# Scan stage: buffer placement in the reused second area and the GpSimd entry waits

A Trainium2 kernel in raw Bass, reviewed for correctness before it was run.

## The reference

~~~python
import numpy as np
import jax
import jax.numpy as jnp
def _softmax(x, axis=-1):
    return jax.nn.softmax(x, axis=axis)
def _gelu(x):
    return jax.nn.gelu(x, approximate=True)
def _silu(x):
    return jax.nn.silu(x)
def _sigmoid(x):
    return jax.nn.sigmoid(x)
def _layernorm(x, axis=-1, eps=1e-05):
    m = jnp.mean(x, axis=axis, keepdims=True)
    v = jnp.var(x, axis=axis, keepdims=True)
    return (x - m) / jnp.sqrt(v + eps)
def _scatter_add(tgt, idx, src, axis=0):
    return tgt.at[idx].add(src)
def _segment_sum(src, seg, n):
    return jax.ops.segment_sum(src, seg, n)
kernel_name = 'mk_macaron_d1_jaxref_r4_d4a4eb'
def setup_inputs(seed: int=0):
    np.random.seed(seed)
    _w = jnp.asarray
    def _L0_attn_setup():
        import jax, jax.numpy as jnp
        import numpy as np
        D_MODEL = 256
        D_STATE = 16
        D_CONV = 4
        EXPAND = 2
        D_INNER = D_MODEL * EXPAND
        def soft_clamp(x, lo, hi, sharp):
            c = (hi + lo) / 2.0
            r = (hi - lo) / 2.0
            return jnp.tanh((x - c) / (r + 1e-08) * sharp) / sharp * r + c
        key = jax.random.key(seed)
        ks = jax.random.split(key, 9)
        B, L = (2, 256)
        x = jax.random.normal(ks[0], (B, L, D_MODEL), jnp.float32)
        norm_w = jnp.ones((D_MODEL,), jnp.float32)
        W_in = jax.random.normal(ks[1], (2 * D_INNER, D_MODEL), jnp.float32) * 0.02
        conv_w = jax.random.normal(ks[2], (D_INNER, 1, D_CONV), jnp.float32) * 0.02
        conv_b = jnp.zeros((D_INNER,), jnp.float32)
        W_dt = jax.random.normal(ks[3], (D_INNER, D_INNER), jnp.float32) * 0.02
        b_dt = jnp.full((D_INNER,), -2.0, jnp.float32)
        W_B = jax.random.normal(ks[4], (D_STATE, D_INNER), jnp.float32) * 0.02
        W_C = jax.random.normal(ks[5], (D_STATE, D_INNER), jnp.float32) * 0.02
        A_log = jax.random.normal(ks[6], (D_INNER, D_STATE), jnp.float32) * 0.1
        D_param = jnp.full((D_INNER,), 0.1, jnp.float32)
        W_out = jax.random.normal(ks[7], (D_MODEL, D_INNER), jnp.float32) * 0.02
        residual_scale = jnp.asarray(0.3, jnp.float32)
        return dict(x=x, norm_w=norm_w, W_in=W_in, conv_w=conv_w, conv_b=conv_b, W_dt=W_dt, b_dt=b_dt, W_B=W_B, W_C=W_C, A_log=A_log, D_param=D_param, W_out=W_out, residual_scale=residual_scale)
    _L0_attn_in = _L0_attn_setup()
    def _L0_ffn_setup():
        import jax, jax.numpy as jnp
        import numpy as np
        def _binarize(w):
            alpha = jax.lax.stop_gradient(jnp.mean(jnp.abs(w), axis=1, keepdims=True))
            bw = alpha * jnp.sign(w)
            return w + jax.lax.stop_gradient(bw - w)
        key = jax.random.key(seed)
        k1, k2, k3, k4, k5 = jax.random.split(key, 5)
        D, H = (256, 1024)
        x = jax.random.normal(k1, (64, 196, D), dtype=jnp.float32)
        w1 = jax.random.normal(k2, (H, D), dtype=jnp.float32) * 0.02
        b1 = jax.random.normal(k3, (H,), dtype=jnp.float32) * 0.02
        w2 = jax.random.normal(k4, (D, H), dtype=jnp.float32) * 0.02
        b2 = jax.random.normal(k5, (D,), dtype=jnp.float32) * 0.02
        return {'x': x, 'w1': w1, 'b1': b1, 'w2': w2, 'b2': b2}
    _L0_ffn_in = _L0_ffn_setup()
    _d = {'L0_attn_x': _L0_attn_in['x'], 'L0_attn_norm_w': _L0_attn_in['norm_w'], 'L0_attn_W_in': _L0_attn_in['W_in'], 'L0_attn_conv_w': _L0_attn_in['conv_w'], 'L0_attn_conv_b': _L0_attn_in['conv_b'], 'L0_attn_W_dt': _L0_attn_in['W_dt'], 'L0_attn_b_dt': _L0_attn_in['b_dt'], 'L0_attn_W_B': _L0_attn_in['W_B'], 'L0_attn_W_C': _L0_attn_in['W_C'], 'L0_attn_A_log': _L0_attn_in['A_log'], 'L0_attn_D_param': _L0_attn_in['D_param'], 'L0_attn_W_out': _L0_attn_in['W_out'], 'L0_attn_residual_scale': _L0_attn_in['residual_scale'], 'L0_ffn_w1': _L0_ffn_in['w1'], 'L0_ffn_b1': _L0_ffn_in['b1'], 'L0_ffn_w2': _L0_ffn_in['w2'], 'L0_ffn_b2': _L0_ffn_in['b2']}
    _x0 = _d['L0_attn_x']
    _d['L0_attn_x'] = jax.random.normal(jax.random.fold_in(jax.random.key(seed), 1), (2, 2048, 256), dtype=_x0.dtype)
    del _x0
    return _d
def reference(L0_attn_x, L0_attn_norm_w, L0_attn_W_in, L0_attn_conv_w, L0_attn_conv_b, L0_attn_W_dt, L0_attn_b_dt, L0_attn_W_B, L0_attn_W_C, L0_attn_A_log, L0_attn_D_param, L0_attn_W_out, L0_attn_residual_scale, L0_ffn_w1, L0_ffn_b1, L0_ffn_w2, L0_ffn_b2):
    def _L0_attn_ref(x, norm_w, W_in, conv_w, conv_b, W_dt, b_dt, W_B, W_C, A_log, D_param, W_out, residual_scale):
        import jax, jax.numpy as jnp
        import numpy as np
        D_MODEL = 256
        D_STATE = 16
        D_CONV = 4
        EXPAND = 2
        D_INNER = D_MODEL * EXPAND
        def soft_clamp(x, lo, hi, sharp):
            c = (hi + lo) / 2.0
            r = (hi - lo) / 2.0
            return jnp.tanh((x - c) / (r + 1e-08) * sharp) / sharp * r + c
        B, L, _ = x.shape
        var = jnp.mean(x * x, axis=-1, keepdims=True)
        xn = x * jax.lax.rsqrt(var + 1e-06) * norm_w
        proj = xn @ W_in.T
        x_branch, gate = (proj[..., :D_INNER], proj[..., D_INNER:])
        xc = jax.lax.conv_general_dilated(jnp.swapaxes(x_branch, 1, 2), conv_w, (1,), [(D_CONV - 1, 0)], dimension_numbers=('NCH', 'OIH', 'NCH'), feature_group_count=D_INNER)
        xc = xc + conv_b[None, :, None]
        xc = jnp.swapaxes(xc, 1, 2)
        xc = xc * jax.nn.sigmoid(xc)
        dt = soft_clamp(jax.nn.softplus(xc @ W_dt.T + b_dt), 0.001, 0.1, 0.5)
        Bp = xc @ W_B.T
        Cp = xc @ W_C.T
        A = -jnp.exp(soft_clamp(A_log, -5.0, 5.0, 0.5))
        dt_A = soft_clamp(dt[..., None] * A[None, None], -8.0, 8.0, 0.5)
        dA = jnp.exp(dt_A)
        dB = dt[..., None] * Bp[:, :, None, :]
        h0 = jnp.zeros((B, D_INNER, D_STATE), jnp.float32)
        def step(h, inp):
            dA_t, dB_t, x_t, C_t, t = inp
            h = h * dA_t + dB_t * x_t[:, :, None]
            nrm = jnp.sqrt(jnp.sum(h * h, axis=(1, 2), keepdims=True))
            fac = jnp.minimum(20.0 / (nrm + 1e-08), 1.0)
            h = jnp.where(t % 10 == 0, h * fac, h)
            y = jnp.einsum('bdn,bn->bd', h, C_t) + D_param * x_t
            return (h, y)
        xs = (jnp.swapaxes(dA, 0, 1), jnp.swapaxes(dB, 0, 1), jnp.swapaxes(xc, 0, 1), jnp.swapaxes(Cp, 0, 1), jnp.arange(L))
        _, ys = jax.lax.scan(step, h0, xs)
        x_ssm = jnp.swapaxes(ys, 0, 1)
        x_out = x_ssm * (gate * jax.nn.sigmoid(gate)) @ W_out.T
        scale = jax.nn.sigmoid(residual_scale) * 0.5
        return x + scale * x_out
    def _L0_ffn_ref(x, w1, b1, w2, b2):
        import jax, jax.numpy as jnp
        import numpy as np
        def _binarize(w):
            alpha = jax.lax.stop_gradient(jnp.mean(jnp.abs(w), axis=1, keepdims=True))
            bw = alpha * jnp.sign(w)
            return w + jax.lax.stop_gradient(bw - w)
        bw1 = _binarize(w1)
        h = jnp.einsum('bsd,hd->bsh', x, bw1) + b1
        h = jax.nn.gelu(h, approximate=False)
        bw2 = _binarize(w2)
        out = jnp.einsum('bsh,dh->bsd', h, bw2) + b2
        return out
    x = L0_attn_x
    x = x + 0.5 * _L0_ffn_ref(_layernorm(x, axis=-1), L0_ffn_w1, L0_ffn_b1, L0_ffn_w2, L0_ffn_b2)
    x = x + _L0_attn_ref(_layernorm(x, axis=-1), L0_attn_norm_w, L0_attn_W_in, L0_attn_conv_w, L0_attn_conv_b, L0_attn_W_dt, L0_attn_b_dt, L0_attn_W_B, L0_attn_W_C, L0_attn_A_log, L0_attn_D_param, L0_attn_W_out, L0_attn_residual_scale)
    x = x + 0.5 * _L0_ffn_ref(_layernorm(x, axis=-1), L0_ffn_w1, L0_ffn_b1, L0_ffn_w2, L0_ffn_b2)
    return x
_drawn_inputs = setup_inputs
def setup_inputs(seed=0):
    import zlib
    import numpy as np
    out = dict(_drawn_inputs(seed))
    spreads = {'L0_attn_norm_w': (1.0, 0.6),
     'L0_attn_conv_b': (0.0, 0.8),
     'L0_attn_b_dt': (-2.0, 0.6),
     'L0_attn_D_param': (0.10000000149011612, 0.6)}
    factors = {'L0_attn_W_in': 8.0,
     'L0_attn_conv_w': 8.0,
     'L0_attn_W_dt': 8.0,
     'L0_attn_W_B': 8.0,
     'L0_attn_W_C': 8.0,
     'L0_attn_A_log': 8.0,
     'L0_attn_W_out': 8.0,
     'L0_ffn_b1': 8.0,
     'L0_ffn_b2': 3.88}
    for name, (base, spread) in spreads.items():
        noise = np.random.default_rng([zlib.crc32(name.encode()), seed]).standard_normal(out[name].shape)
        drawn = base * np.exp(spread * noise) if base else spread * noise
        out[name] = jnp.asarray(drawn.astype(out[name].dtype))
    for name, factor in factors.items():
        out[name] = (out[name] * factor).astype(out[name].dtype)
    return out
~~~

## The kernel before

This version passed the check below.

Parts that the change does not touch are left out, as marked.

~~~python
import math
from collections import namedtuple
from contextlib import ExitStack
import concourse.bass as bass
from concourse import mybir
F32 = mybir.dt.float32
F32R = mybir.dt.float32r
ALU = mybir.AluOpType
ACT = mybir.ActivationFunctionType
AX = mybir.AxisListType
P = 128
B, L, D = 2, 2048, 256
E = 512
N = 16
H = 1024
TAPS = 4
KD, KE, KH = D // P, E // P, H // P
TT = 256
TILES = L // TT
G = B * TT // P
COLS = B * TT
S = 10
W = S + 1
ROWS = KE * B * N
CB = 12
CT = CB * S
BLOCKS = -(-L // S)
CHUNKS = -(-BLOCKS // CB)
LP = ((CHUNKS + 1) * CB + 1) * S + 8
HALF = CT // 2
DT_MID, DT_HALF = (0.1 + 0.001) / 2, (0.1 - 0.001) / 2
A_HALF = 5.0
DTA_HALF = 8.0
SHARP = 0.5
CLAMP = 20.0
FIRST = 80 * 1024
SECOND = 96 * 1024
Pre = namedtuple("Pre", """sync gpsimd tensor scalar vector exp_v log_v tanh_v softplus dt_u store_dt_u order turn_of
    ring_done ring_read sg_out xc_out r_out u_out dt_out bc_out u_ready r_ready x1_ready t2_done t3_done conv_steps xc_ready
    zT_ready yT_ready v_place""")
def pre_stage(nc, dram, w, areas, banks, sem):
    own, first, second = areas
    RING, GF, XT = 4, 4, 3
    LAST = TILES - 1
# ... lines 45 to 54 left out
    zn = first.put("zn", [P, G, D])
    xbuf = second.put("xbuf", [P, KE, B, TAPS - 1 + TT])
    cv = second.put("cv", [P, KE, COLS])
    win = second.put("win", [P, KD, 2 * E])
    zT = second.put("zT", [P, KD, COLS])
    wdt = second.put("wdt", [P, KE, E])
    sg = second.put("sg", [P, KE, COLS])
    xc = second.put("xc", [P, 2, KE, COLS])
    v_place = second.offset
    v = second.put("v", [P, KE, COLS])
    e = second.put("e", [P, KE, COLS])
    dt = second.put("dt", [P, KE, COLS])
    u = second.put("u", [P, KE, COLS])
    bcs = second.put("bcs", [2 * N, COLS])
    wbc = own.put("wbc", [P, KE, 2 * N])
    convw = own.put("convw", [P, KE, TAPS])
# ... lines 71 to 96 left out
    dt_ready, u_ready = sem("dt_ready"), sem("u_ready")
    r_out, sg_out, bc_out, dt_out, u_out = (sem(n) for n in ("r_out", "sg_out", "bc_out", "dt_out", "u_out"))
    x_in = [sem(f"x_in{q}") for q in range(XT)]
    xc_out = [sem(f"xc_out{q}") for q in range(2)]
    order = [("up", i, m) for i in range(2) for m in range(KH)]
    for i in range(TILES):
# ... lines 103 to 111 left out
    CONV = KE * TAPS
# ... lines 113 to 145 left out
    def sync(sp, scan, post):
# ... lines 147 to 180 left out
        for i in range(TILES):
# ... lines 182 to 185 left out
            sp.wait_ge(xc_ready, 2 * (i + 1))
            store(sp, "xc", xc[:, i % 2], xc_out[i % 2], i)
            sp.wait_ge(ring_read, use["gate", i, KE - 1] + 1)
            store(sp, "sg", sg[:], sg_out, i)
            if i >= 1:
                store_dt_u(sp, i - 1)
# ... lines 192 to 337 left out
    def scalar(act, scan, post):
# ... lines 339 to 370 left out
        def silu_xc(i):
            for c in range(2):
                act.wait_ge(conv_steps, CONV * i + (c + 1) * KE * TAPS // 2)
                if i >= 2 and c == 0:
                    act.wait_ge(xc_out[i % 2], 16 * (i // 2))
                    act.wait_ge(u_ready, i - 1)
                act.activation(xc[:, i % 2, 2 * c:2 * c + 2, :], cv[:, 2 * c:2 * c + 2, :],
                               ACT.Silu).then_inc(xc_ready, 1)
        def silu_gate(i):
            if i >= 1:
                act.wait_ge(sg_out, 16 * i)
            for m in range(KE):
                src = held(("gate", i, m))
# ... lines 384 to 432 left out
            if 1 <= i < LAST:
                gelus(i + 1)
            if i + 2 < TILES:
                high_x(i + 2)
            silu_xc(i)
            silu_gate(i)
            if i >= 1:
                exp_v(act, i - 1)
            if i < LAST:
                scale_y(i + 1, 0)
            if i >= 1:
                log_v(act, i - 1)
            if i < LAST:
                scale_y(i + 1, 1)
            if i == LAST:
                scan.tanhs(act, 0, 14, 20)
            if i >= 1:
                tanh_v(act, i - 1)
            if i == 4:
                scan.decay_rates(act)
                post.residual_scale(act)
            if i < LAST:
                add_bias(i)
        scan.tanhs(act, 0, 20, 52)
        copy_bc(LAST)
        scan.tanhs(act, 0, 52, KE * N)
    def vector(dve, scan, post):
        def apply1(i):
            dve.wait_ge(ln1.rstd_ready, i + 1)
            if i >= 1:
                dve.wait_ge(t1_done, KD * i)
            for k in range(G):
                dve.tensor_scalar(xn[:, k, :], xt[:, i % XT, k, :], ln1.mv[:, k, 0:1], ln1.rs[:, k:k + 1],
                                  ALU.subtract, ALU.mult).then_inc(xn_ready, 1)
        def stats1(i):
            dve.wait_ge(x_in[i % XT], 32 * (i // XT + 1))
            if i >= 1:
                dve.wait_ge(xn_ready, G * i)
            ln1.on_dve(dve, xt[:, i % XT], i, 1e-5)
        def low_x(i):
            for k in range(KD):
                dve.wait_ge(hi_ready, KD * i + k + 1)
                dve.tensor_tensor(xT[:, 1, k, :], psT[:, k, :], xT[:, 0, k, :].bitcast(F32),
                                  ALU.subtract).then_inc(lo_ready, 1)
        def split_g(i, m0, m1):
            if i >= 1 and m0 == 0:
                dve.wait_ge(dn_done, KD * i)
            for m in range(m0, m1):
                dve.wait_ge(ring_read, use["up", i, m] + 1)
                dve.tensor_copy(g[:, 0, m, :], gf[:, m % GF, :]).then_inc(split_hi, 1)
                dve.wait_ge(split_hi, KH * i + m + 1)
                dve.tensor_tensor(g[:, 1, m, :], gf[:, m % GF, :], g[:, 0, m, :].bitcast(F32),
                                  ALU.subtract).then_inc(split_lo, 1)
        def residual(i):
            dve.wait_ge(t2_done, i + 1)
            if i >= 1:
                dve.wait_ge(r_ready, G * i)
                dve.wait_ge(zn_ready, G * i)
            dve.tensor_tensor(x1[:], psN[:], xt[:, i % XT], ALU.add).then_inc(x1_ready, 1)
            dve.wait_ge(x1_ready, i + 1)
            if i >= 1:
                dve.wait_ge(ln2_steps, 6 * i)
                dve.wait_ge(rz_ready, i)
            ln2.on_dve(dve, x1, i, 1e-5)
        def apply2(i):
            dve.wait_ge(rz_ready, i + 1)
            if i >= 1:
                dve.wait_ge(t3_done, KD * i)
            for k in range(G):
                dve.tensor_scalar(zn[:, k, :], x1[:, k, :], ln2.mv[:, k, 0:1], rz[:, k:k + 1],
                                  ALU.subtract, ALU.mult).then_inc(zn_ready, 1)
        def convolve(i):
            if i >= 1:
                dve.wait_ge(xc_ready, 2 * i)
            n = CONV * i
            for c0 in range(0, KE, 2):
                for tap in range(TAPS):
                    for c in (c0, c0 + 1):
                        if tap == 0:
                            dve.wait_ge(ring_read, use["x", i, c] + 1)
                        else:
                            dve.wait_ge(conv_steps, n - 1)
                        out = cv[:, c, :].rearrange("p (b t) -> p b t", b=B)
                        src = xbuf[:, c, :, tap:tap + TT]
                        if tap == 0:
                            dve.tensor_scalar(out, src, convw[:, c, 0:1], convb[:, c:c + 1],
                                              ALU.mult, ALU.add).then_inc(conv_steps, 1)
                        else:
                            dve.scalar_tensor_tensor(out=out, in0=src, scalar=convw[:, c, tap:tap + 1],
                                                     in1=out, op0=ALU.mult, op1=ALU.add
                                                     ).then_inc(conv_steps, 1)
                        n += 1
            dve.wait_ge(conv_steps, n)
            dve.tensor_copy(xbuf[:, :, :, 0:TAPS - 1], xbuf[:, :, :, TT:]).then_inc(halo_done, 1)
            dve.wait_ge(halo_done, i + 2)
        def mean_abs(raw, means_of, size):
            dve.tensor_reduce(means_of[:], raw, AX.X, ALU.add, apply_absolute_value=True).then_inc(sums, 1)
            dve.wait_ge(sums, 1 if means_of is w.a1 else 2)
            dve.tensor_scalar(means_of[:], means_of[:], size, None, ALU.mult).then_inc(means, 1)
        def abs_v(i):
            dve.wait_ge(ring_read, use["dt", i, KE - 1] + 1)
            dve.wait_ge(dt_ready, i)
            dve.scalar_tensor_tensor(out=e[:], in0=v[:], scalar=-1.0, in1=v[:], op0=ALU.mult,
                                     op1=ALU.max).then_inc(abs_done, 1)
        def add_bias(i):
            dve.wait_ge(ring_read, use["dt", i, 0])
            dve.wait_ge(th_ready, i)
            for m in range(KE):
                dve.wait_ge(ring_done, use["dt", i, m] + 1)
                dve.tensor_scalar(v[:, m, :], psR[:, use["dt", i, m] % RING, :], bdt[:, m:m + 1], None,
                                  ALU.add).then_inc(ring_read, 1)
        dve.memset(pad[:], 0.0).then_inc(pad_zero, 1)
        dve.memset(xbuf[:, :, :, 0:TAPS - 1], 0.0).then_inc(halo_done, 1)
        dve.memset(dtbias[:], -DT_MID * SHARP / (DT_HALF + 1e-8)).then_inc(set_up, 1)
        dve.memset(ones[:], 1.0).then_inc(set_up, 1)
        stats1(0)
        apply1(0)
        dve.wait_ge(w1n_in, 16)
        mean_abs(w1n, w.a1, 1.0 / D)
        low_x(0)
        stats1(1)
        apply1(1)
        split_g(0, 0, KH)
        dve.wait_ge(w2n_in, 16)
        mean_abs(w2n, w.a2, 0.5 / H)
        dve.wait_ge(b_in, 32)
        dve.tensor_scalar(w.b2[:], w.b2[:], 0.5, None, ALU.mult).then_inc(means, 1)
        low_x(1)
        residual(0)
        split_g(1, 0, KH // 2)
        apply2(0)
        split_g(1, KH // 2, KH)
        dve.wait_ge(p_in, 16 * 7)
        dve.wait_ge(padded, 48)
        for i in range(TILES):
            if i + 2 < TILES:
                stats1(i + 2)
                apply1(i + 2)
            if i == LAST:
                abs_v(i - 1)
            convolve(i)
            if 1 <= i < LAST:
                split_g(i + 1, 0, KH)
            if i + 2 < TILES:
                low_x(i + 2)
            if i >= 1:
                softplus(dve, i - 1)
            if i < LAST:
                residual(i + 1)
            if i >= 1:
                dt_u(dve, i - 1)
            if i < LAST:
                apply2(i + 1)
            if i == 4:
                scan.decay_scale(dve)
                post.residual_steps(dve)
        add_bias(LAST)
        abs_v(LAST)
    return Pre(sync, gpsimd, tensor, scalar, vector, exp_v, log_v, tanh_v, softplus, dt_u, store_dt_u, order, use,
               ring_done, ring_read, sg_out, xc_out, r_out, u_out, dt_out, bc_out, u_ready, r_ready, x1_ready, t2_done,
               t3_done, conv_steps, xc_ready, zT_ready, yT_ready, v_place)
NB = BLOCKS
UNITS = NB * B
PAIRS = -(-NB // 2)
NCH = KE * N
HB = CB // 2
HALVES = -(-NB // HB)
RING = 4
DB = 16
GR = NCH // DB
FB = NB - (NB // DB) * DB
DCHUNKS = 1 + NB // DB
AHEAD = 4
DRING = 6
Scan = namedtuple("Scan", """sync gpsimd tensor scalar vector load_first tanhs decay_rates decay_scale
    decay_ready y_out y_copied y_summed inp_ready""")
def chunk_of(j):
    return (0, j) if j < FB else (1 + (j - FB) // DB, (j - FB) % DB)
def blocks_of(c):
    return FB if c == 0 else DB
def first_of(c):
    return 0 if c == 0 else FB + (c - 1) * DB
def scan_stage(nc, dram, w, areas, banks, sem, pre):
    own, first, second = areas
    dtc = own.put("dtc", [P, 2, KE * B, DB * S])
    uc = [own.put(f"uc{k}", [P, KE * B, HALF]) for k in range(2)]
    bc = [own.put(f"bc{q}", [P, 2, B, N, S]) for q in range(RING)]
    a16 = own.put("a16", [P, NCH])
    ones = own.put("sc_ones", [P, P])
    sq = own.put("sc_sq", [P, B, NCH])
    ss = own.put("sc_ss", [P, B])
    nq = own.put("nq", [P, B])
    qs = own.put("qs", [P, B])
    rc = own.put("rc", [P, B])
    u0 = own.put("u0", [P, KE * B, 2])
    b0 = own.put("b0", [P, B, N, 2])
    tb = first.put("tb", [P, DB, DB, B, GR, S])
    decay = second.put("decay", [P, DRING, NCH * W])
    h = second.put("h", [P, 2, B, NCH, W])
    hc = second.put("hc", [P, 2, ROWS, 2 * S])
    second.part(pre.v_place - second.offset)
    yc = second.put("yc", [P, 2, KE * B, CT])
    psI = [banks[:, 0:2].rearrange("p k c -> p (k c)"), banks[:, 6:8].rearrange("p k c -> p (k c)")]
    psU = banks[:, 2:4]
    psQ, psY = banks[:, 4], banks[:, 5]
    a_in, s_in, blk_out, consts = sem("a_in"), sem("s_in"), sem("blk_out"), sem("s_consts")
    dt_in = [sem(f"dt_in{q}") for q in range(2)]
    u_in = [sem(f"u_in{q}") for q in range(2)]
    bc_in = [sem(f"bc_in{q}") for q in range(RING)]
    zeroed, a_steps, tanh_done, decay_ready = (sem(n) for n in ("s_zeroed", "a_steps", "tanh_done", "decay_ready"))
    u_moved, inp_ready, carry_ready, h_ready = (sem(n) for n in ("u_moved", "inp_ready", "carry_ready", "h_ready"))
    sq_ready, sum_ready, q_copied, q_held = (sem(n) for n in ("sq_ready", "sum_ready", "q_copied", "q_held"))
    norm_ready, hc_ready, y_summed, y_copied = (sem(n) for n in ("norm_ready", "hc_ready", "y_summed", "y_copied"))
    y_out = [sem(f"y_out{q}") for q in range(2)]
    def inp(m):
        return psI[m % B][:, 0:NCH * W].rearrange("p (r e) -> p r e", e=W)
    def state(m):
        return h[:, (m // B) % 2, m % B]
    def tanh_rows(c, r):
        k, i = r // GR, r % GR
        held = tb[:, 0:blocks_of(c), k] if c % 2 == 0 else tb[:, k, 0:blocks_of(c)]
        return held[:, :, :, i, :]
    def tanh_block(j, b):
        c, k = chunk_of(j)
        return tb[:, k, :, b] if c % 2 == 0 else tb[:, :, k, b]
    def tile_of(t):
        return min(t // TT, TILES - 1)
    def relayout(sp, c):
        sp.wait_ge(pre.bc_out, 16 * (tile_of((c + 1) * CT) + 1))
        for q in range(2):
            for b in range(B):
                sp.dma_start(
                    dram["blk"][c * CB:(c + 1) * CB, q, b, :, :].rearrange("k n t -> n k t"),
                    dram["bc"][q * N:(q + 1) * N, b, c * CT + 1 - q:c * CT + 1 - q + CT]
                    .rearrange("n (k t) -> n k t", t=S)).then_inc(blk_out, 16)
    def load_dt(sp, c):
        t0, n = first_of(c) * S + 1, blocks_of(c) * S
        sp.wait_ge(pre.dt_out, 16 * (tile_of(t0 + n - 1) + 1))
        sp.dma_start(dtc[:, c % 2, :, 0:n], dram["dt"][:, :, t0:t0 + n]).then_inc(dt_in[c % 2], 16)
    def load_u(sp, g):
        sp.wait_ge(pre.u_out, 16 * (tile_of((g + 1) * HALF) + 1))
        sp.dma_start(uc[g % 2][:], dram["u"][:, :, g * HALF + 1:g * HALF + 1 + HALF]
                     ).then_inc(u_in[g % 2], 16)
    def load_bc(sp, j):
        sp.dma_start(bc[j % RING][:], dram["blk"][j:j + 1].rearrange("o q b n t -> o (q b n t)")
                     .broadcast_to([P, 2 * B * N * S])).then_inc(bc_in[j % RING], 16)
    def load_first(sp):
        sp.dma_start(a16[:], dram["alog"]).then_inc(a_in, 16)
        load_dt(sp, 0)
        relayout(sp, 0)
        load_u(sp, 0)
        load_u(sp, 1)
        load_dt(sp, 1)
        sp.dma_start(u0[:], dram["u"][:, :, 0:2]).then_inc(s_in, 16)
        for b in range(B):
            sp.dma_start(b0[:, b], dram["bc"][0:N, b:b + 1, 0:2].rearrange("n b t -> b n t")
                         .broadcast_to([P, N, 2])).then_inc(s_in, 16)
        sp.wait_ge(blk_out, 64)
        for j in range(RING - 1):
            load_bc(sp, j)
        relayout(sp, 1)
    def sync(sp, pre, post):
        def store_y(c, pairs):
            sp.wait_ge(y_copied, c * HB + pairs)
            sp.dma_start(dram["y"][:, :, c * CT:c * CT + pairs * 2 * S],
                         yc[:, c % 2, :, 0:pairs * 2 * S]).then_inc(y_out[c % 2], 16)
        for j in range(NB):
            c, k = j // CB, j % CB
            dc, dk = chunk_of(j)
            if dk == 1 and dc + 2 < DCHUNKS:
                sp.wait_ge(tanh_done, (dc + 1) * NCH)
                load_dt(sp, dc + 2)
            if j == 4:
                pre.store_dt_u(sp, TILES - 1)
            if k == 1 and c + 2 < CHUNKS:
                relayout(sp, c + 2)
            if k % HB == 1 and j // HB + 2 < HALVES:
                sp.wait_ge(u_moved, j // HB + 1)
                load_u(sp, j // HB + 2)
            if j + RING - 1 < NB:
                if (j + RING - 1) % CB == 0:
                    sp.wait_ge(blk_out, ((j + RING - 1) // CB + 1) * 64)
                if j > 0:
                    sp.wait_ge(hc_ready, j * B)
                load_bc(sp, j + RING - 1)
            if k == 2 and c > 0:
                store_y(c - 1, HB)
            if dc == DCHUNKS - 1 and dk in (10, 14):
                sp.wait_ge(decay_ready, (j - 2) * B)
                post.fetch(sp, dk // 14)
        last = (PAIRS - 1) // HB
        if (NB - 1) % CB < 2:
            store_y(last - 1, HB)
        store_y(last, PAIRS - last * HB)
    def gpsimd(pool):
        pool.memset(ones[:], 1.0 / CLAMP ** 2).then_inc(consts, 1)
        def norm(m):
            b = m % B
            pool.wait_ge(q_copied, m + 1)
            pool.tensor_scalar(qs[:, b:b + 1], nq[:, b:b + 1], 3.0e38, 1.0, ALU.min,
                               ALU.max).then_inc(q_held, 1)
            if m >= B:
                pool.wait_ge(carry_ready, m - B + 1)
            pool.wait_ge(q_held, m + 1)
            pool.tensor_tensor(rc[:, b:b + 1], qs[:, b:b + 1], w.mhalf[:, 0:1], ALU.pow).then_inc(norm_ready, 1)
        def weigh(m):
            j, b = m // B, m % B
            pl = j // 2
            pool.wait_ge(h_ready, m + B + 1)
            if b == 0 and j % 2 == 0 and pl >= 2:
                pool.wait_ge(y_summed, pl - 1)
            pool.tensor_tensor(
                hc[:, pl % 2, :, j % 2 * S:(j % 2 + 1) * S]
                .rearrange("p (c b n) e -> p c b n e", c=KE, b=B)[:, :, b],
                state(m)[:, :, 0:S].rearrange("p (c n) e -> p c n e", c=KE),
                bc[j % RING][:, 1, b].unsqueeze(1).broadcast_to([P, KE, N, S]),
                ALU.mult).then_inc(hc_ready, 1)
        for m in range(B):
            norm(m)
        pool.wait_ge(pre.ring_read, len(pre.order))
        pool.wait_ge(pre.sg_out, 16 * TILES)
        pool.wait_ge(pre.xc_out[0], 16 * TILES // 2)
        pool.wait_ge(pre.u_ready, TILES - 1)
        for m in range(UNITS):
            if m + B < UNITS:
                norm(m + B)
            weigh(m)
    def tensor(pe, post):
        def total(m):
            b = m % B
            pe.wait_ge(sq_ready, m + 1)
            if m >= 1:
                pe.wait_ge(q_copied, m)
            pe.matmul(psQ[:, b:b + 1], ones[:], ss[:, b:b + 1], start=True, stop=True).then_inc(sum_ready, 1)
        def move_u(g):
            pe.wait_ge(u_in[g % 2], 16 * (g // 2 + 1))
            if g >= 2:
                pe.wait_ge(inp_ready, (g - 1) * HB * B)
            pe.matmul(psU[:, g % 2, 0:KE * B * HALF], w.ident[:], uc[g % 2][:].rearrange("p a t -> p (a t)"),
                      start=True, stop=True).then_inc(u_moved, 1)
        def readout(p, n0, n1):
            if n0 == 0:
                pe.wait_ge(hc_ready, min((p + 1) * 2 * B, UNITS))
                if p >= 1:
                    pe.wait_ge(y_copied, p)
            wide = 2 * S if 2 * p + 1 < NB else S
            for n in range(n0, n1):
                rhs = hc[:, p % 2].rearrange("p (c n) t -> p c n t", n=N)[:, :, n, 0:wide]
                mm = pe.matmul(psY[:, 0:KE * B * wide], w.ident[:], rhs,
                               start=(n == 0), stop=(n == N - 1))
            if n1 == N:
                mm.then_inc(y_summed, 1)
        pe.wait_ge(consts, 1)
        pe.wait_ge(pre.ring_read, len(pre.order))
        move_u(0)
        for m in range(B):
            total(m)
        for m in range(UNITS):
            if m + B < UNITS:
                total(m + B)
            if m % (HB * B) == 4 and m // (HB * B) + 1 < HALVES:
                move_u(m // (HB * B) + 1)
            p, quarter = (m - 4) // 4, m % 4
            if p >= 0:
                readout(p, quarter * 4, quarter * 4 + 4)
        for p in range((UNITS - 4) // 4, PAIRS):
            n0 = (UNITS % 4) * 4 if p == (UNITS - 4) // 4 else 0
            if p == PAIRS - 1:
                post.project(pe, 0)
            readout(p, n0, N)
    def decay_rates(act):
        act.wait_ge(a_in, 16)
        act.activation(a16[:], a16[:], ACT.Tanh, scale=SHARP / (A_HALF + 1e-8)).then_inc(a_steps, 1)
        act.wait_ge(a_steps, 1)
        act.activation(a16[:], a16[:], ACT.Exp, scale=A_HALF / SHARP).then_inc(a_steps, 1)
    def decay_scale(dve):
        dve.wait_ge(a_steps, 2)
        dve.tensor_scalar(a16[:], a16[:], -SHARP / (DTA_HALF + 1e-8), None, ALU.mult).then_inc(a_steps, 1)
    def tanhs(act, c, lo, hi):
        if lo == 0:
            act.wait_ge(dt_in[c % 2], 16 * (c // 2 + 1))
            if c == 0:
                act.wait_ge(a_steps, 3)
        for r in range(lo, hi):
            if c >= 1 and r // GR < blocks_of(c - 1):
                act.wait_ge(decay_ready, (first_of(c - 1) + r // GR + 1) * B)
            k = r // N
            act.activation(
                tanh_rows(c, r),
                dtc[:, c % 2, k * B:(k + 1) * B, 0:blocks_of(c) * S].rearrange("p b (k e) -> p k b e", e=S),
                ACT.Tanh, scale=a16[:, r:r + 1]).then_inc(tanh_done, 1)
    def scalar(act, pre):
        def squares(m):
            b = m % B
            act.wait_ge(h_ready, m + 1)
            if m >= B:
                act.wait_ge(sum_ready, m - B + 1)
            act.activation(sq[:, b, :], state(m - B)[:, :, S], ACT.Square,
                           accum_out=ss[:, b:b + 1]).then_inc(sq_ready, 1)
        def copy_q(m):
            b = m % B
            act.wait_ge(sum_ready, m + 1)
            if m >= B:
                act.wait_ge(q_held, m - B + 1)
            act.activation(nq[:, b:b + 1], psQ[:, b:b + 1], ACT.Copy).then_inc(q_copied, 1)
        def decays(m):
            j, b = m // B, m % B
            c, k = chunk_of(j)
            if k == 0 and b == 0:
                act.wait_ge(tanh_done, (c + 1) * NCH)
            if m >= DRING:
                act.wait_ge(h_ready, m - DRING + B + 1)
            act.activation(
                decay[:, m % DRING].rearrange("p (g i e) -> p g i e", g=DB, e=W)[:, :, :, 1:],
                tanh_block(j, b), ACT.Exp, scale=DTA_HALF / SHARP).then_inc(decay_ready, 1)
        def carry(m):
            b = m % B
            act.wait_ge(norm_ready, m + 1)
            act.wait_ge(inp_ready, m + 1)
            act.activation(inp(m)[:, :, 0], state(m - B)[:, :, S], ACT.Copy,
                           scale=rc[:, b:b + 1]).then_inc(carry_ready, 1)
        def copy_y(p):
            wide = 2 * S if 2 * p + 1 < NB else S
            c, o = p // HB, p % HB * 2 * S
            if p % HB == 0 and c >= 2:
                act.wait_ge(y_out[c % 2], 16 * (c // 2))
            act.wait_ge(y_summed, p + 1)
            act.activation(yc[:, c % 2, :, o:o + wide],
                           psY[:, 0:KE * B * wide].rearrange("p (c t) -> p c t", t=wide),
                           ACT.Copy).then_inc(y_copied, 1)
        def rows_at(m):
            c, k = chunk_of((m + AHEAD - B) // B)
            if c + 1 >= DCHUNKS:
                return c + 1, []
            half = [k * GR + i for i in range(GR)][m % B * 2:m % B * 2 + 2]
            if k == blocks_of(c) - 1:
                half = [k * GR + i for i in range(GR)] if m % B == 0 else []
            if m == 0:
                half = list(range(GR)) + half
            spare = FB * GR + m - 1
            if c == 0 and FB * GR <= spare < NCH:
                half.append(spare)
            return c + 1, half
        for m in range(B):
            squares(m)
        for m in range(AHEAD):
            decays(m)
            if m < B:
                copy_q(m)
        for m in range(B):
            carry(m)
        pre.exp_v(act, TILES - 1)
        pre.log_v(act, TILES - 1)
        for m in range(UNITS):
            c, rows = rows_at(m)
            if m == 1:
                act.wait_ge(pre.r_out, 32 * TILES)
            if m + B < UNITS:
                squares(m + B)
            if m % 4 == 0 and m >= 8:
                copy_y((m - 8) // 4)
            for r in rows[:1]:
                tanhs(act, c, r, r + 1)
            if m + B < UNITS:
                copy_q(m + B)
            for r in rows[1:]:
                tanhs(act, c, r, r + 1)
            if m + AHEAD < UNITS:
                decays(m + AHEAD)
            if m + B < UNITS:
                carry(m + B)
            if m == 1:
                pre.tanh_v(act, TILES - 1)
        for p in range((UNITS - 1 - 8) // 4 + 1, PAIRS):
            copy_y(p)
    def vector(dve, pre, post):
        def inputs(m):
            j, b = m // B, m % B
            g, o = j // HB, j % HB * S
            if j % HB == 0 and b == 0:
                dve.wait_ge(u_moved, g + 1)
            if b == 0:
                dve.wait_ge(bc_in[j % RING], 16 * (j // RING + 1))
            if m >= B:
                dve.wait_ge(h_ready, m + 1)
            dve.tensor_tensor(
                inp(m)[:, :, 1:].rearrange("p (c n) e -> p c n e", c=KE),
                psU[:, g % 2, 0:KE * B * HALF].rearrange("p (c b t) -> p b c t", b=B, t=HALF)
                [:, b, :, o:o + S].unsqueeze(2).broadcast_to([P, KE, N, S]),
                bc[j % RING][:, 0, b].unsqueeze(1).broadcast_to([P, KE, N, S]),
                ALU.mult).then_inc(inp_ready, 1)
        def scan(m):
            dve.wait_ge(carry_ready, m + 1)
            dve.wait_ge(decay_ready, m + 1)
            if m >= 2 * B:
                dve.wait_ge(hc_ready, m - 2 * B + 1)
            dve.tensor_tensor_scan(state(m).rearrange("p r e -> p (r e)"), decay[:, m % DRING],
                                   psI[m % B][:, 0:NCH * W], 0.0, ALU.mult, ALU.add).then_inc(h_ready, 1)
        dve.wait_ge(pre.xc_ready, 2 * TILES)
        dve.wait_ge(pre.zT_ready, KD * TILES)
        dve.wait_ge(pre.yT_ready, KD * TILES)
        dve.wait_ge(pre.ring_done, pre.turn_of["gate", TILES - 1, KE - 1] + 1)
        dve.memset(decay[:].rearrange("p q (r e) -> p (q r) e", e=W)[:, :, 0], 0.0).then_inc(zeroed, 1)
        dve.wait_ge(s_in, 48)
        for b in range(B):
            dve.tensor_tensor(
                state(b - B)[:, :, S].rearrange("p (c n) -> p c n", c=KE),
                u0[:, :, 0].rearrange("p (c b) -> p b c", b=B)[:, b].unsqueeze(2).broadcast_to([P, KE, N]),
                b0[:, b, :, 0].unsqueeze(1).broadcast_to([P, KE, N]),
                ALU.mult).then_inc(h_ready, 1)
        dve.wait_ge(zeroed, 1)
        for m in range(B):
            inputs(m)
        for m in range(UNITS):
            scan(m)
            if m + B < UNITS:
                inputs(m + B)
            if m == 1:
                pre.softplus(dve, TILES - 1)
            if m == 3:
                pre.dt_u(dve, TILES - 1)
            if m == UNITS - 2:
# ... lines 955 to 960 left out
def post_stage(nc, dram, out, w, areas, banks, sem, pre, scan):
    own, first, second = areas
    GF = 4
    psT, psX, psM, psD = banks[:, 0:2], banks[:, 2:4].rearrange("p k (h d) -> p (k h) d", d=D), banks[:, 4:6], banks[:, 6:8]
# ... lines 965 to 977 left out
    xT = first.put("q_xT", [P, 2, KD, COLS], F32R)
    g = second.put("q_g", [P, 2, KH, COLS], F32R)
    gf = second.put("q_gf", [P, GF, COLS])
    yT = second.put("q_yT", [P, KD, COLS])
    res = second.put("q_res", [P, 2, G, D])
    par_in, w_in, scale_steps = sem("par_in"), sem("w_in"), sem("scale_steps")
    y_in, xc_in, sg_in, r_in = ([sem(f"{n}{q}") for q in range(2)] for n in ("y_in", "xc_in", "sg_in", "r_in"))
# ... lines 985 to 994 left out
    def fetch(sp, i):
# ... lines 996 to 1003 left out
        load("y", ys, y_in)
        sp.wait_ge(pre.xc_out[i % 2], 16 * (i // 2 + 1))
        load("xc", xc, xc_in)
        sp.wait_ge(pre.sg_out, 16 * (i + 1))
        load("sg", sg, sg_in)
        if i == 0:
# ... lines 1010 to 1194 left out
class Area:
    def __init__(self, nc, offset, size):
        self.nc, self.offset, self.end = nc, offset, offset + size
    def put(self, name, shape, dtype=F32):
        place = self.part(-(-4 * math.prod(shape[1:]) // 32) * 32)
        return self.nc.alloc_sbuf_tensor_at(name, shape, dtype, offset=place)
    def part(self, size):
        place, self.offset = self.offset, self.offset + size
        assert self.offset <= self.end
        return place
class FfnWeights:
# ... lines 1206 to 1228 left out
def build(nc, dram, out):
    def scratch(name, shape):
        return nc.dram_tensor(f"scratch_{name}", shape, F32, kind="Internal").ap()
# ... lines 1232 to 1240 left out
    with ExitStack() as ctx:
        def sem(name):
            return ctx.enter_context(nc.semaphore(name))
        start = -(-nc.sbuf_base // 64) * 64
        own = Area(nc, start, nc.sbuf_usable_end - start)
        first, second = own.part(FIRST), own.part(SECOND)
        def areas():
            return own, Area(nc, first, FIRST), Area(nc, second, SECOND)
        banks = ctx.enter_context(nc.psum_tensor("banks", [P, 8, COLS], F32))
        w = FfnWeights(own)
# ... lines 1251 to 1280 left out
def kernel(L0_attn_x, L0_attn_norm_w, L0_attn_W_in, L0_attn_conv_w, L0_attn_conv_b, L0_attn_W_dt, L0_attn_b_dt,
# ... lines 1282 to 1303 left out
    for name, x in ins.items():
        x = np.ascontiguousarray(x)
        arrays[f"in_{name}"] = x
        dram[name] = nc.dram_tensor(f"in_{name}", x.shape, mybir.dt.from_np(x.dtype), kind="ExternalInput").ap()
    out = nc.dram_tensor("out_y", (B, L, D), F32, kind="ExternalOutput").ap()
# ... lines 1309 to 1312 left out
~~~

## The change

The scan stage reuses the SBUF area of the pre stage. This version packs `yc` directly behind `hc` instead of skipping ahead to the address where the pre stage keeps `v`, which leaves more room at the end of the area. It also shortens the entry sequence of the GpSimd engine, which now waits for the last PSUM ring read and for `u_ready` before the first `weigh`, and no longer for the `sg` and `xc` stores.

~~~diff
--- before.py
+++ after.py
@@ -629,9 +629,8 @@
     tb = first.put("tb", [P, DB, DB, B, GR, S])
     decay = second.put("decay", [P, DRING, NCH * W])
     h = second.put("h", [P, 2, B, NCH, W])
     hc = second.put("hc", [P, 2, ROWS, 2 * S])
-    second.part(pre.v_place - second.offset)
     yc = second.put("yc", [P, 2, KE * B, CT])
     psI = [banks[:, 0:2].rearrange("p k c -> p (k c)"), banks[:, 6:8].rearrange("p k c -> p (k c)")]
     psU = banks[:, 2:4]
     psQ, psY = banks[:, 4], banks[:, 5]
@@ -749,10 +748,10 @@
                 ALU.mult).then_inc(hc_ready, 1)
         for m in range(B):
             norm(m)
         pool.wait_ge(pre.ring_read, len(pre.order))
-        pool.wait_ge(pre.sg_out, 16 * TILES)
-        pool.wait_ge(pre.xc_out[0], 16 * TILES // 2)
+        pass
+        pass
         pool.wait_ge(pre.u_ready, TILES - 1)
         for m in range(UNITS):
             if m + B < UNITS:
                 norm(m + B)
~~~

## The check

The check is the build for the chip, then a run in the instruction-level simulator with its race detector on. The run must end, and the outputs must be finite and agree with the reference within bounds. The ways it can end:

A. it passes
B. a data race: two accesses to the same memory (SBUF, PSUM or DRAM) that nothing orders, a PSUM bank conflict among them
C. a semaphore race: a wait that different increments can meet, or an increment or clear that is not ordered with a wait and can change what the wait sees
D. deadlock or hang: instructions wait on each other for ever, whether the build finds the cycle, the simulator stops, or the run times out
E. NaN or inf turns up in an output or on the way
F. wrong values: finite, but they differ from the reference by more than the check allows
G. a read of memory that was never written or still holds another tile's data, or an access out of bounds
H. the build refuses the kernel: no space, an operand or instruction that the hardware rules do not allow, or a check of the builder such as low-precision accumulation
I. the chip stops the program with an error

## The review, before the run

**Layout of the second area, bytes per partition, from the visible `put` calls.**
- Pre stage: `xbuf` 0–8288, `cv` to 16480, `win` to 24672, `zT` to 28768, `wdt` to 36960, `sg` 36960–45152, `xc` 45152–61536 (`xc[:, 0]` ends at 53344), `v` from 61536. The end is 96352 of 98304, so hidden puts could shift this by at most 1952 bytes.
- Scan stage: `decay` 0–16896, `h` to 28160, `hc` 28160–48640.
- `yc` was at 61536–69216, inside `v`. It is now at 48640–56320, inside `xc`. Its first half is 48640–52480 and its second half 52480–56320, which reaches into `xc[:, 1]`.
- The area shrinks, so there is no space problem.

**`hc` against the last `sg` store.** The writer is GpSimd in `weigh`; the earlier reader is the DMA from `store(sp, "sg", sg[:], sg_out, i)`. The first half of `hc` starts at 28160 with 80 bytes per row, so row 110 starts at 36960, the first byte of `sg`. `weigh(0)` writes rows 96–111 for c = 3, so it already overwrites `sg[:, 0, 0:10]`.

What remains to order it:
- `ring_read` at `len(pre.order)` shows that ScalarE wrote `sg`, not that the DMA read it.
- `silu_gate(i)` waits for `sg_out` at 16·i, at most 112. The eighth store brings it to 128.
- `h_ready` at 3 needs `scan(0)`, which needs `carry_ready`, `decay_ready`, `u_moved` and `bc_in[0]`. The loads behind these come from `load_first`. That must be issued by about tile 5, because ScalarE waits for `a_in` in `decay_rates` at i == 4 and SP needs later ScalarE results. They precede the tile 7 store, so even FIFO queue order would not help.
- `act.wait_ge(pre.r_out, 32 * TILES)` concerns another buffer.
- `post.fetch` waits for `sg_out`, but only near the end of the scan.

Nothing visible orders this pair. The deleted `pool.wait_ge(pre.sg_out, 16 * TILES)` was the edge.

**`hc` and `yc` against the last `xc` stores.** `silu_xc` waits for at most 48 on each `xc_out`; the final value is 64.
- The second half of `hc` covers 45152–48640, the start of `xc[:, 0]`. The tile 6 store reads it, and the deleted `xc_out[0]` wait was its guard.
- `copy_y(0)` writes `yc` at 48640 onward, over the same `xc[:, 0]`. Its chain `y_summed` ← `hc_ready` ← GpSimd inherited that same guard.
- From `copy_y(6)` the second half of `yc` lies partly over `xc[:, 1]`. No scan instruction ever waited for `xc_out[1]` at 64, so this pair would be open even with both waits kept.

**Does elapsed time close it?** ScalarE runs many `tanhs` rows before the scan, so the stores have probably landed by then and the values would be right. A race detector asks for a semaphore edge. The Trainium skill's page "DMA: Bandwidth & Descriptors" says that the completion semaphore is the ordering an author has.

**Checked and found safe.**
- `xc[:, 0]` read by `dt_u(6)`: covered by `u_ready` at TILES - 1.
- `xc[:, 1]` read by `dt_u(7)` on VectorE at m == 3: precedes `scan(27)`, on which `copy_y(6)` depends.
- TensorE reads of `xc`, `zT` and `wdt`: covered by the full `ring_read`.
- `decay` and `h` over `xbuf`, `cv`, `win`, `zT`: VectorE waits unchanged.
- `yc` reuse: `y_out` waits unchanged.
- Deadlock: only waits were removed, and no increment changed.
- PSUM, shapes, dtypes and arithmetic: untouched.
- Uninitialised reads: `copy_y` writes each part of `yc` before `store_y` reads it.

**Least trusted place:** the GpSimd entry to the `weigh` loop, then the new address of `yc`. The remaining doubt is a wait in lines not shown, which would have made the deleted waits redundant.

A 6%, B 89%, C 1%, D 1%, E 0.5%, F 1.5%, G 0.5%, H 0.5%, I 0%.

Forecast: B

## The result

The version failed with a data race.

~~~text
RaceCondition: Single-core race (core 0)
WRITE(hc_118) without proper synchronization with prior op READ(sg_71) that updates sg_out to 128, but this WRITE only waited on sg_out >= 112. The prior op is SDMA packets on HWDGE queue of SP (qSPDynamicHW) engines 0,1,2,3,4,5,6,7,8,9,10,11,12,13,14,15 (#99 on engine 0).
Prior Instruction I-312 :  SP DMACopy wait:S[ring_read]>=163 out=[dt.float32@scratch_sg_set+1792:[[2048, 1024], [1, 1], [1, 256]]] in=[dt.float32@sg_71_set:[[2048, 128], [256, 8], [1, 256]]] queue=qSPDynamicHW mode=Copy oob_is_err=True cce_op=AluOpType.bypass single_packet=False ant_dge_precooked=False  update:S[sg_out]+=16
Current Instruction I-1333 :  PL TensorTensor wait:S[h_ready]>=3 out=[dt.float32@hc_118_set:[[5120, 128], [640, 4], [20, 16], [1, 10]]] in=[dt.float32@h_117_set:[[2816, 128], [11, 64], [1, 10]], dt.float32@bc0_102_set+320:[[640, 128], [0, 4], [1, 160]]] op=AluOpType.mult  update:S[hc_ready]++1
~~~

## Why

**The fault.** The scan stage puts `hc` over the pre stage's `sg`, and the change deletes the wait that kept the two apart in time:

- `pool.wait_ge(pre.sg_out, 16 * TILES)` became `pass`.

**Which instructions.** The current instruction is `weigh(0)`.
- It waits for `h_ready` at 3, and `pool.wait_ge(h_ready, m + B + 1)` gives 3 only for m = 0.
- Its `bc` operand starts at element 320, which is q = 1, b = 0 of `[2, B, N, S]`.

The prior instruction is the `sg` store of tile 7. It writes at column 1792 = 7 · 256 of the scratch tensor, and it is the eighth increment of 16, so it brings `sg_out` to 128.

**The overlap.** By the visible puts, `sg` lies at bytes 36960–45152 of the second area.
- `hc` starts at 28160 (`decay` 16896 plus `h` 11264), with 80 bytes per row.
- Row 110 starts at 28160 + 8800 = 36960. Unit 0 writes rows 96–111 for c = 3, ten floats each.
- Rows 110 and 111 therefore land on `sg[:, 0, 0:10]` and `sg[:, 0, 20:30]`, which the DMA may still be reading.

**Why 112.** `silu_gate(i)` has `act.wait_ge(sg_out, 16 * i)`, so ScalarE's last such wait is 16 · 7 = 112. That wait protects the writing of `sg` for tile 7 and covers the first seven stores. GpSimd inherits it through the semaphores it still waits on. `ring_read` at `len(pre.order)` shows that the ring was read, not that the tile 7 store has finished reading `sg`. Nothing on the path to `weigh(0)` waits for 128.

**The repair.** No repair is shown for this version. For the reported pair the smallest one is to restore `pool.wait_ge(pre.sg_out, 16 * TILES)` before the `weigh` loop (not run on its own). It is a cure and not a silencer: the wait is on the completion semaphore of the DMA that reads the bytes.

By the same arithmetic further overlaps are left to check, and whether that wait alone covers them is not shown (not run); two of them:
- **Second deleted wait.** The second half of `hc` is 38400–48640 and `xc[:, 0]` starts at 45152. `weigh(4)`, the first unit with pl = 1, writes rows 96–111 of that half, inside `xc[:, 0]`. The tile 6 store reads that half and brings `xc_out[0]` to 64, while `silu_xc` waits for at most 48. `pool.wait_ge(pre.xc_out[0], 16 * TILES // 2)` was the direct edge for it.
- **New address of `yc`.** Without `second.part(pre.v_place - second.offset)`, `yc[:, 1]` is 52480–56320, over `xc[:, 1]` from 53344. `copy_y(6)` is its first writer. No visible wait of the scan reaches `xc_out[1]` at 64; the direct cure is to bring the skip back or to add such a wait.

Restoring all three places gives the version before, which passed.

**What has nothing to do with the message.** The `second.part` deletion moves only `yc`. `hc` is put before that line and has the same address in both versions. The wait on `u_ready` is unchanged.

**Not settled.** The run stopped at the first race, so the two further pairs are inferred. Lines left out could hold a wait that orders them. SP also issues the `xc` store of each tile before its `sg` store. The Trainium skill's page "DMA: Bandwidth & Descriptors" says that within one queue of one DMA engine a later descriptor's completion means that an earlier one has finished reading. So `sg_out` at 112 may already cover the tile 6 `xc` read, and at 128 the tile 7 one, if both stores use the same engines. Whether the detector counts that order is not shown. How long the tile 7 store is really in flight is not shown.

## On a chip

It is a real missing order and not only an objection of the checker: if the store of tile 7 were still reading `sg` when `weigh(0)` writes, scan products could reach the scratch copy of the gate and make the output wrong without an error. The Trainium skill's page "DMA: Bandwidth & Descriptors" supports this, since it says that an intermediate semaphore value does not tell which bytes have landed and that the full increment means all have. Whether the timing would ever bring the two together on a chip is not shown.

## The review in hindsight

The review forecast B and named the exact pair: `weigh(0)` on GpSimd against the last `sg` store. The deciding step was the count "`silu_gate(i)` waits for `sg_out` at 16·i, at most 112. The eighth store brings it to 128." It rested on the byte layout that put row 110 of `hc` on the first byte of `sg`. The tool printed the same two numbers. The review also saw that elapsed time is no edge for a race detector.

One closing step was weaker than it could be: "`post.fetch` waits for `sg_out`, but only near the end of the scan." The visible calls pass `dk // 14`, which is 0 or 1, and the wait is `16 * (i + 1)`, so those calls ask for only 16 and 32. They could not order the eighth store at any time. The overlap was also given as `sg[:, 0, 0:10]` alone, while row 111 hits `sg[:, 0, 20:30]` as well. The review also called the `xc[:, 1]` pair open even with both waits kept, without weighing that SP issues the tile 7 `xc` store before the tile 7 `sg` store. None of these points changes the forecast.

## What to carry to other kernels

When one stage reuses another's memory, list every DMA that still reads the old buffer and find a wait on the final count of its completion semaphore before the first new write. A wait inside the producer's loop can stop one store short: here it reached 112 of 128. A semaphore that shows the buffer was filled says nothing about whether the store out of it has finished. Before deleting an entry wait, lay out the byte ranges of both stages and see which pair it guarded.
